# A change to a kernel

A Trainium2 kernel in raw Bass. Each change is traced through the code before it is run; then its result is given, and at the end why.

## The inputs

From the reference program:

~~~python
kernel_name = 'mk_cond_seq_d2_seqx_r4_1e7ce3'
~~~

The reference program's inputs, by name, type and shape:

~~~text
x: float32 [8, 256, 256]
cond_1024: float32 [8, 256]
mask_BxSxSx11_ik0: int32 [8, 256, 256, 11]
L0_cond_W_self: float32 [256, 512]
L0_cond_b_self: float32 [256]
L0_cond_w_bias: float32 [11]
L0_cond_b_bias: float32 []
L0_cond_Wq: float32 [2, 256, 256]
L0_cond_bq: float32 [2, 256]
L0_cond_Wk: float32 [2, 256, 256]
L0_cond_bk: float32 [2, 256]
L0_cond_Wout: float32 [2, 16, 16, 256]
L0_cond_bout: float32 [2, 256]
L1_cond_Wm: float32 [256, 1536]
L1_cond_bm: float32 [1536]
L1_cond_Lam_re: float32 [64]
L1_cond_Lam_im: float32 [64]
L1_cond_B_re: float32 [64, 256]
L1_cond_B_im: float32 [64, 256]
L1_cond_C_re: float32 [256, 64]
L1_cond_C_im: float32 [256, 64]
L1_cond_D_diag: float32 [256]
L1_cond_log_step: float32 [64]
L1_cond_Wc: float32 [256, 512]
L1_cond_bc: float32 [512]
L1_cond_W1: float32 [256, 1024]
L1_cond_b1: float32 [1024]
L1_cond_W2: float32 [1024, 256]
L1_cond_b2: float32 [256]
~~~

## The kernel

This version passes the check below. Parts that the changes do not touch are left out, as marked.

~~~python
from contextlib import ExitStack
import numpy as np
import concourse.bass as bass
from concourse import mybir
F32 = mybir.dt.float32
F32R = mybir.dt.float32r
I32 = mybir.dt.int32
ALU = mybir.AluOpType
ACT = mybir.ActivationFunctionType
AX_X = mybir.AxisListType.X
P = 128
B = 8
N = 256
F = 256
KT = F // P
NT = N // P
# ... lines 17 to 19 left out
M = 20
L = 11
HM = H * M
HB = P // G
CH = 6
CR = CH * M
# ... lines 26 to 28 left out
KV = B * M
GB = 4
GR = GB * M
S = 64
FF = 4 * F
FT = FF // P
# ... lines 35 to 50 left out
C_SIGN = C_TIME + N
# ... lines 52 to 90 left out
def build(nc, dram):
    ctx = ExitStack()
    with ctx:
        def sb(name, shape, dt=F32):
            return ctx.enter_context(nc.sbuf_tensor(name, shape, dt))
        def sem(name):
            return ctx.enter_context(nc.semaphore(name))
        def f32(ap):
            return ap.bitcast(F32)
# ... lines 100 to 103 left out
        gsel_r = sb("gsel_r", [P, GB, CR], F32R)
# ... lines 105 to 109 left out
        w1 = stage[:, 0:2].rearrange("p a (b n) -> p (a b) n", n=FF)
        w2 = stage[:, 2:4].rearrange("p a (b n) -> p (a b) n", n=F)
        wself_h, wself_l = sb("wself_h", [P, KT, F], F32R), sb("wself_l", [P, KT, F], F32R)
        wq_h, wq_l = sb("wq_h", [P, KT, D * F], F32R), sb("wq_l", [P, KT, D * F], F32R)
        gl_h, gl_l = sb("gl_h", [P, FT, N], F32R), sb("gl_l", [P, FT, N], F32R)
        wk_h, wk_l, wout_h, wout_l = (g[:, k * FT // 2:(k + 1) * FT // 2].rearrange("p (k a) n -> p k (a n)", k=KT)
                                      for g in (gl_h, gl_l) for k in range(2))
        w1_h, w1_l = sb("w1_h", [P, KT, FF], F32R), sb("w1_l", [P, KT, FF], F32R)
        w2_h, w2_l = sb("w2_h", [P, FT, F], F32R), sb("w2_l", [P, FT, F], F32R)
        NMOD = 8 * KT
        late = sb("late", [P, KT * NMOD * P])
        wmod = late[:, :].rearrange("p (k n) -> p k n", k=KT)
# ... lines 122 to 124 left out
        condT = sb("condT", [P, KT, P])
        rows = sb("rows", [1, F + D * F])
        small = sb("small", [P, 2 * D * KT + NMOD + FT + 2 * KT])
        bq, bk, bmod, b12 = (small[:, a:b] for a, b in (
            (0, D * KT), (D * KT, 2 * D * KT), (2 * D * KT, 2 * D * KT + NMOD),
            (2 * D * KT + NMOD, 2 * D * KT + NMOD + FT + 2 * KT)))
        lbias = sb("lbias", [P, L + 1])
        wbias, bbias = lbias[:, 0:L], lbias[:, L:L + 1]
        xkv = sb("xkv", [P, KT, KV])
        xkv_h, xkv_l = sb("xkv_h", [P, KT, KV], F32R), sb("xkv_l", [P, KT, KV], F32R)
        nzkv = sb("nzkv", [P, KV], F32R)
# ... lines 136 to 142 stand in the diff
        sc = sb("sc", [P, 40])
        sci = sb("sci", [P, 1], I32)
        bri = sb("bri", [P, 2, F])
        bw = sb("bw", [P, 2, F])
        bt = sb("bt", [P, 3, F])
        bwT = sb("bwT", [P, KT, 2, P])
        cri = sb("cri", [P, 2, F])
        cw = sb("cw", [P, 2, F])
# ... lines 151 to 155 left out
        xT = sb("xT", [P, KT, N])
        x = sb("x", [P, NT, F])
        adj = sb("adj", [P, NT * D * M, L], I32)
        x_h, x_l = sb("x_h", [P, KT, N], F32R), sb("x_l", [P, KT, N], F32R)
# ... lines 160 to 197 left out
        sign = const[:, C_SIGN:C_SIGN + 1]
        fh, fl = v(6), v(7)
        kr, ki, kis, krs = v(23), v(24), v(26), v(27)
        tb = [v[:, k] for v in (res, y2_kept, uT) for k in range(2)]
        ps = ctx.enter_context(nc.psum_tensor("ps", [P, 8, 512], F32))
        ROWS, FEAT, SCORE, PROB, B6, B7 = 0, 1, 2, 4, 6, 7
        VO = PROB, B7
        def bank(n, *dims):
            size = int(np.prod(dims))
            return ps[:, n, 0:size] if len(dims) == 1 else ps[:, n, 0:size].rearrange(
                "p (a b) -> p a b", a=dims[0])
        s_const, s_wselfq, s_rows, s_small, s_lam, s_bri, s_cri, s_wmod = (sem(n) for n in (
            "const_loaded", "wselfq_loaded", "rows_loaded", "small_loaded", "lam_loaded", "b_loaded",
            "c_loaded", "wmod_loaded"))
# ... lines 212 to 214 left out
        high = sem("high_parts")
        low, low_mlp = sem("low_parts"), sem("low_parts_mlp")
        at = {n: k + 1 for k, n in enumerate(split_order)}
        parts = {"wself": (wself, wself_h, wself_l), "xkv": (xkv, xkv_h, xkv_l), "wk": (wk, wk_h, wk_l),
                 "wq": (wq, wq_h, wq_l), "wout": (wout, wout_h, wout_l), "w1": (w1, w1_h, w1_l),
                 "w2": (w2, w2_h, w2_l)}
        cleared, consts_r, cond_ready, qw_ready, kv_sums, nzkv_ready = (sem(n) for n in (
# ... lines 222 to 224 left out
        vo_ready, vo_hs, vo_ls, vo_spread, vo_copied = (sem(n) for n in (
            "vo_ready", "vo_h_ready", "vo_l_ready", "vo_spread", "vo_copied"))
        mod_ready, mod_copied, params_step = sem("mod_ready"), sem("mod_copied"), sem("params_ready")
        s5_step, turns, rot_ready, bw_ready, cw_ready, bwt_ready, bwt_copied = (sem(n) for n in (
            "s5_step", "turns_ready", "rot_ready", "bw_ready", "cw_ready", "bwt_ready", "bwt_copied"))
        tables_step, weights_step = sem("tables_step"), sem("weights_step")
        turn_parts, b_scales = sem("turn_parts_ready"), sem("b_scales_ready")
        s_xT, s_x, s_adj, s_out = (sem(n) for n in ("xT_loaded", "x_loaded", "adj_loaded", "out_stored"))
        x_high, x_low = sem("x_high"), sem("x_low")
# ... lines 234 to 242 left out
        pt_ready, pt_copied, attended, y_ready = (sem(n) for n in (
# ... lines 244 to 254 left out
        ff_ready, ff_copied, fft_ready, res_ready = (sem(n) for n in (
            "ff_ready", "ff_copied", "fft_ready", "res_ready"))
        block = ctx.enter_context(nc.Block())
        GIVEN = 1
        def waited(eng, signal, value):
            if not (isinstance(value, int) and value <= 0):
                eng.wait_ge(signal, value)
        def stepper(eng, chain):
            count = {}
            def step(ins, signal=chain):
                count[signal.name] = count.get(signal.name, 0) + 1
                ins.then_inc(signal, 1)
# ... lines 267 to 273 stand in the diff
            turn(None, None, B - 1, B - 2)
            turn(None, None, None, B - 1)
        @block.sync
        def _(sp):
            def load_xT(u):
                waited(sp, x_low, u)
                sp.dma_start(xT[:], dram["xT"][bass.ds(u, 1)].rearrange("b p k n -> (b p) k n")).then_inc(s_xT, 16)
            def load_adj(u):
                waited(sp, counted, u)
                waited(sp, label_floats, u)
                sp.dma_start(adj[:], dram["adj"][bass.ds(u, 1)].rearrange("b p t l -> (b p) t l")).then_inc(s_adj, 16)
            def load_x(u):
                waited(sp, y_ready, u)
# ... lines 287 to 297 left out
            for name in ("wk", "wq"):
                sp.dma_start(parts[name][0][:], dram[name]).then_inc(loaded[name], 16)
# ... lines 300 to 325 left out
        def _(pool):
# ... lines 327 to 341 left out
            def x_parts(u):
                pool.wait_ge(x_high, u + 1)
                pool.tensor_tensor(x_l[:], xT[:], f32(x_h[:]), ALU.subtract).then_inc(x_low, 1)
            def label_weights(u):
                pool.wait_ge(label_floats, u + 1)
                pool.tensor_tensor(weighed[:], weighed[:], wbias[:].unsqueeze(1).broadcast_to([P, NT * D * M, L]),
                                   ALU.mult).then_inc(label_weighed, 1)
            def key_blocks(u):
                waited(pool, scored, NT * u)
                keys = kh[:, :, bass.ds(u * M, M)]
                pool.tensor_tensor(kbd[:], keys.unsqueeze(2).broadcast_to([P, D * KT, HB, M]),
                                   const[:, C_KMASK:C_KMASK + HB].unsqueeze(1).unsqueeze(3)
# ... lines 354 to 359 stand in the diff
                                   ALU.mult).then_inc(vbd_ready, 1)
            def probabilities(u, t):
                pool.wait_ge(inverted, NT * u + t + 1)
                pool.tensor_tensor(soft[:, t], soft[:, t], srec[:, t].unsqueeze(2).broadcast_to([P, D * H, M]),
                                   ALU.mult).then_inc(probs_ready, 1)
            def rstd_of(u, k):
                pool.wait_ge(mv_s[k], NT * u + NT)
                pool.tensor_tensor(veps[:, k], mv[:, k, :, 1], eps[:], ALU.add).then_inc(veps_s[k], 1)
                pool.wait_ge(veps_s[k], u + 1)
                pool.tensor_tensor(rstd[:, k], veps[:, k], half[:], ALU.pow).then_inc(rstd_s[k], 1)
                pool.wait_ge(rstd_s[k], u + 1)
                pool.tensor_tensor(mrs[:, k], mv[:, k, :, 0], rstd[:, k], ALU.mult).then_inc(mrs_s[k], 1)
            def take_s5_params(u):
                waited(pool, a_ready, KT * u)
                pool.tensor_copy(cur_a[:], par_a[:, bass.ds(u, 1), :].rearrange("p b k -> p (b k)")).then_inc(cur_a_s, 1)
            def take_mlp_params(u):
                waited(pool, m_ready, KT * u)
                pool.tensor_copy(cur_f[:], par_f[:, bass.ds(u, 1), 0:4].rearrange("p b k -> p (b k)")).then_inc(cur_f_s, 1)
            def take_gate(u):
                pool.wait_ge(ff_copied, KT * (GIVEN + u))
                pool.tensor_copy(cur_g[:], par_f[:, bass.ds(u, 1), 4:8].rearrange("p b k -> p (b k)")).then_inc(cur_g_s, 1)
            def skip_term(u):
# ... lines 382 to 397 stand in the diff
                if ub is not None:
# ... lines 399 to 407 stand in the diff
                    rstd_of(ub, 1)
                if un is not None:
                    x_parts(un)
                if ua is not None:
                    rstd_of(ua, 0)
# ... lines 413 to 425 left out
            for part in (PI2_H, PI2_M, PI2_L):
                step(pool.tensor_scalar(w, n, part, None, ALU.mult))
                step(pool.tensor_tensor(th, th, w, ALU.subtract))
            step(pool.tensor_scalar(r, th, 1.0 / TWO_PI, None, ALU.mult))
            step(pool.tensor_scalar(fh, r, 4096.0, ROUND, ALU.mult, ALU.add))
            step(pool.tensor_scalar(fh, fh, ROUND, 1.0 / 4096, ALU.subtract, ALU.mult))
            step(pool.tensor_tensor(fl, r, fh, ALU.subtract), turn_parts)
            pool.wait_ge(kh_copied, D * KT)
            pool.wait_ge(s_const, 16)
# ... lines 435 to 445 stand in the diff
            step(pool.tensor_tensor(nr, a, cs, ALU.mult))
            step(pool.tensor_scalar(nr, nr, 1.0, None, ALU.subtract))
# ... lines 448 to 450 left out
            step(pool.tensor_tensor(den, den, e, ALU.add))
            step(pool.tensor_tensor(kr, nr, lr, ALU.mult))
            step(pool.tensor_tensor(e, ni, li, ALU.mult))
            step(pool.tensor_tensor(kr, kr, e, ALU.add))
            step(pool.tensor_tensor(ki, ni, lr, ALU.mult))
            step(pool.tensor_tensor(e, nr, li, ALU.mult))
            step(pool.tensor_tensor(ki, ki, e, ALU.subtract))
            step(pool.memset(c2, -1.0))
            step(pool.tensor_tensor(den, den, c2, ALU.pow))
            step(pool.tensor_tensor(kr, kr, den, ALU.mult))
            step(pool.tensor_tensor(ki, ki, den, ALU.mult))
# ... lines 462 to 472 stand in the diff
            def tokens_high(u):
                act.wait_ge(s_xT, 16 * u + 16)
                waited(act, feat_ready, u)
                act.activation(x_h[:], xT[:], ACT.Copy).then_inc(x_high, 1)
            def label_float(u):
                act.wait_ge(s_adj, 16 * u + 16)
                waited(act, label_sums, u)
                act.activation(weighed[:], adj[:], ACT.Copy).then_inc(label_floats, 1)
            def features_high(u):
                act.wait_ge(feat_ready, u + 1)
                act.activation(sf_h[:], bank(FEAT, KT, N), ACT.Copy).then_inc(feat_h, 1)
            def queries(u, d):
                act.wait_ge(q_ready, D * u + d + 1)
                for k in range(KT):
                    act.activation(qT[:, d, k], bank(ROWS + d, KT, N)[:, k], ACT.Identity,
                                   bias=bq[:, d * KT + k:d * KT + k + 1]).then_inc(q_copied, 1)
            def additive(u):
                act.wait_ge(addt_ready, u + 1)
                act.activation(addT[:], bank(PROB + 1, NT, P), ACT.Copy).then_inc(addt_copied, 1)
            def exponentials(u, t):
                act.wait_ge(shifted_s, NT * u + t + 1)
                act.activation(soft[:, t], soft[:, t], ACT.Exp).then_inc(exped, 1)
            def transposed(u, t):
                act.wait_ge(pt_ready, NT * u + t + 1)
                act.activation(pT[0:CR, t], ps[0:CR, PROB:PROB + D, 0:NC * P], ACT.Copy).then_inc(pt_copied, 1)
            def s5_input(u):
                act.wait_ge(lnt_ready[0], u + 1)
                act.wait_ge(cur_a_s, u + 1)
                for k in range(KT):
                    act.activation(uT[:, k], bank(B6, KT, N)[:, k], ACT.Identity, bias=cur_a[:, 2 + k:3 + k],
                                   scale=cur_a[:, k:k + 1]).then_inc(u_ready, 1)
            def mlp_input(u):
                act.wait_ge(lnt_ready[1], u + 1)
                act.wait_ge(cur_f_s, u + 1)
                waited(act, m_ls, u)
                for k in range(KT):
                    act.activation(mt[:, k], bank(B6, KT, N)[:, k], ACT.Identity, bias=cur_f[:, 2 + k:3 + k],
                                   scale=cur_f[:, k:k + 1]).then_inc(m_ready, 1)
            def gelus(u, q):
                if q == 0:
                    act.wait_ge(ff_ready, KT * (GIVEN + u))
                act.wait_ge(h_ready, FT // 2 * u + q + 1)
# ... lines 515 to 517 left out
                act.wait_ge(gelu_s, FT * u + 2 * q + 2)
                act.activation(gl_h[:, 2 * q:2 * q + 2], gl[:, 2 * q:2 * q + 2], ACT.Copy).then_inc(gl_hs, 1)
            def mlp_output(u):
                act.wait_ge(cur_g_s, u + 1)
                for k in range(KT):
# ... lines 523 to 551 stand in the diff
                    label_float(un)
                    tokens_high(un)
# ... lines 554 to 571 stand in the diff
            act.dma_start(small[:], dram["small"]).then_inc(s_small, 16)
            act.dma_start(lbias[:], dram["lbias"].broadcast_to([P, L + 1])).then_inc(s_small, 16)
            high_part("wself")
            high_part("xkv")
            tokens_high(0)
            high_part("wk")
            act.dma_start(bri[:], dram["b_ri"]).then_inc(s_bri, 16)
            act.dma_start(cri[:], dram["c_ri"]).then_inc(s_cri, 16)
            act.wait_ge(skv_ready, 1)
            act.activation(skv_h[:], bank(SCORE, KT, KV), ACT.Copy).then_inc(skv_hs, 1)
# ... lines 582 to 589 left out
            label_float(0)
            high_part("wout")
            queries(0, 0)
            queries(0, 1)
            act.wait_ge(turns, 2)
# ... lines 595 to 618 stand in the diff
            def three(out, wh, wl, xh, xl, first, last):
                pe.matmul(out, wh, xh, start=first, stop=False, skip_group_check=True)
                pe.matmul(out, wh, xl, start=False, stop=False, skip_group_check=True)
                return pe.matmul(out, wl, xh, start=False, stop=last, skip_group_check=True)
            def rowsums(u):
                pe.wait_ge(x_high, u + 1)
                pe.wait_ge(x_low, u + 1)
                waited(pe, q_copied, D * KT * u)
                for k in range(KT):
                    for part in (x_h, x_l):
                        last = pe.matmul(bank(ROWS, N), ones_r[:], part[:, k], start=k == 0 and part is x_h,
                                         stop=k == KT - 1 and part is x_l)
                last.then_inc(row_sums, 1)
            def features(u):
                waited(pe, y_ready, u)
# ... lines 634 to 639 left out
                for f in range(KT):
                    last = pe.matmul(bank(FEAT, KT, N)[:, f], qw[:, f * P:(f + 1) * P], nz[:], start=False,
                                     stop=f == KT - 1, skip_group_check=True)
                last.then_inc(feat_ready, 1)
            def queries(u, d):
# ... lines 645 to 647 left out
                for f in range(KT):
                    cols = slice(d * F + f * P, d * F + (f + 1) * P)
                    for k in range(KT):
                        last = three(bank(ROWS + d, KT, N)[:, f], wq_h[:, k, cols], wq_l[:, k, cols],
                                     sf_h[:, k], sf_l[:, k], k == 0, k == KT - 1)
                last.then_inc(q_ready, 1)
            def additive(u):
                pe.wait_ge(add_ready, 2 * u + 2)
                waited(pe, pt_copied, NT * u)
                for t in range(NT):
                    last = pe.transpose(bank(PROB + 1, NT, P)[:, t], addn[:, t].rearrange("p d m -> p (d m)"), ident)
                last.then_inc(addt_ready, 1)
            def scores(u, t):
# ... lines 661 to 714 left out
            def s5_in(u):
                pe.wait_ge(u_ready, KT * u + KT)
                for s in range(2):
                    for k in range(KT):
                        last = pe.matmul(bank(B6, 2, N)[:, s], bwT[:, k, s], uT[:, k], start=k == 0,
                                         stop=k == KT - 1)
                last.then_inc(bu_ready, 1)
            def s5_out(u):
                pe.wait_ge(cz_s, u + 1)
                for f in range(KT):
                    for s in range(2):
                        last = pe.matmul(bank(B6, KT, N)[:, f], cw[:, s, f * P:(f + 1) * P], cz[:, s],
                                         start=s == 0, stop=s == 1)
                last.then_inc(c_ready, 1)
            def s5_transposes(u):
                pe.wait_ge(a_ready, KT * (u + 1))
                for t in range(NT):
                    for k in range(KT):
                        last = pe.transpose(bank(B6, NT, F)[:, t, k * P:(k + 1) * P],
                                            aT[:, k, t * P:(t + 1) * P], ident)
                last.then_inc(at_ready, 1)
            def mlp_up(u, q):
# ... lines 737 to 741 left out
                if q >= 2:
                    pe.wait_ge(gelu_s, FT * u + 2 * q - 2)
                for j in range(2):
                    cols = slice((2 * q + j) * P, (2 * q + j + 1) * P)
                    for k in range(KT):
                        last = three(bank((PROB, B7)[q % 2], 2, N)[:, j], w1_h[:, k, cols],
                                     w1_l[:, k, cols], m_h[:, k], m_l[:, k], k == 0, k == KT - 1)
                last.then_inc(h_ready, 1)
            def mlp_down(u, q, ua):
                if q == 0 and ua is not None:
                    pe.wait_ge(shifted_s, NT * ua + 1)
                pe.wait_ge(gl_hs, FT // 2 * u + q + 1)
                pe.wait_ge(gl_ls, FT // 2 * u + q + 1)
                for f in range(KT):
                    cols = slice(f * P, (f + 1) * P)
                    for k in (2 * q, 2 * q + 1):
                        last = three(ps[:, SCORE + f, 0:N], w2_h[:, k, cols], w2_l[:, k, cols], gl_h[:, k],
                                     gl_l[:, k], k == 0, k == FT - 1)
                    if q == FT // 2 - 1:
                        last.then_inc(ff_ready, 1)
            def mlp_transposes(u):
                for k in range(KT):
                    pe.wait_ge(ff_copied, KT * (GIVEN + u) + k + 1)
                    for t in range(NT):
# ... lines 766 to 790 stand in the diff
                    s5_out(ub)
                if ua is not None:
# ... lines 793 to 819 stand in the diff
            for k in range(KT):
                pe.matmul(bank(B6, F), condT[:, k], wselfq[:, k], start=k == 0, stop=False)
            pe.wait_ge(s_rows, 16)
            pe.wait_ge(s_const, 16)
            pe.matmul(bank(B6, F), const[0:1, C_ROW:C_ROW + P], rows[:, 0:F], start=False, stop=True)\
                .then_inc(cond_ready, 1)
            pe.wait_ge(high, at["xkv"])
            pe.wait_ge(low, at["xkv"])
            for k in range(KT):
                for part in (xkv_h, xkv_l):
                    last = pe.matmul(bank(B7, KV), ones_r[:], part[:, k], start=k == 0 and part is xkv_h,
                                     stop=k == KT - 1 and part is xkv_l)
            last.then_inc(kv_sums, 1)
            rowsums(0)
            for f in range(KT):
# ... lines 835 to 837 left out
                if f == 0:
                    pe.wait_ge(qw_ready, 3)
                    pe.wait_ge(nzkv_ready, 4)
                last = pe.matmul(out, qw[:, cols], nzkv[:], start=False, stop=True, skip_group_check=True)
            last.then_inc(skv_ready, 1)
            features(0)
            pe.wait_ge(high, at["wk"])
            pe.wait_ge(low, at["wk"])
            pe.wait_ge(skv_hs, 1)
            pe.wait_ge(skv_ls, 1)
            for d in range(D):
                for f in range(KT):
                    cols = slice(d * F + f * P, d * F + (f + 1) * P)
                    for k in range(KT):
                        last = three(bank(SCORE + 1 + d, KT, KV)[:, f], wk_h[:, k, cols], wk_l[:, k, cols],
                                     skv_h[:, k], skv_l[:, k], k == 0, k == KT - 1)
                last.then_inc(kh_ready, 1)
            pe.wait_ge(high, at["wq"])
# ... lines 856 to 881 stand in the diff
            scores(0, 1)
            pe.wait_ge(high, at["wout"])
            pe.wait_ge(low, at["wout"])
            pe.wait_ge(kh_copied, D * KT)
            for g in range(B // GB):
                out, keys = ps[0:GR, VO[g], :], slice(g * GR, (g + 1) * GR)
                for k in range(KT):
# ... lines 889 to 919 stand in the diff
            def nonzero(u):
                dve.wait_ge(row_sums, u + 1)
                dve.tensor_scalar(nz[0:64], ps[0:64, ROWS, 0:N], 0.0, const[0:64, bass.ds(u + C_BSEL, 1)],
                                  ALU.not_equal, ALU.mult).then_inc(nz_ready, 1)
            def features_low(u):
                dve.wait_ge(feat_h, u + 1)
                dve.tensor_tensor(sf_l[:], bank(FEAT, KT, N), f32(sf_h[:]), ALU.subtract).then_inc(feat_l, 1)
            def label_counts(u):
                dve.wait_ge(s_adj, 16 * u + 16)
                dve.tensor_reduce(count[:], adj[:], AX_X, ALU.add).then_inc(counted, 1)
            def label_biases(u):
# ... lines 931 to 933 left out
                dve.tensor_reduce(vbias[:], weighed[:], AX_X, ALU.add).then_inc(label_sums, 1)
# ... lines 935 to 940 left out
                waited(dve, addt_ready, u)
                dve.tensor_copy(addn[:, :, :, 0:M].bitcast(F32R), addv[:]).then_inc(add_ready, 1)
                dve.wait_ge(add_ready, 2 * u + 1)
                dve.tensor_tensor(addn[:, :, :, M:2 * M].bitcast(F32R), addv[:], addn[:, :, :, 0:M],
                                  ALU.subtract).then_inc(add_ready, 1)
            def shift(u, t):
# ... lines 947 to 954 left out
            def sums(u, t):
                dve.wait_ge(exped, NT * u + t + 1)
                dve.tensor_reduce(ssum[:, t], soft[:, t], AX_X, ALU.add).then_inc(summed, 1)
                dve.wait_ge(summed, NT * u + t + 1)
                dve.reciprocal(srec[:, t], ssum[:, t]).then_inc(inverted, 1)
            def residual(u):
                dve.wait_ge(attended, u + 1)
                dve.wait_ge(s_x, 16 * u + 16)
                dve.scalar_tensor_tensor(out=y[:], in0=bank(FEAT, NT, F), scalar=0.0, in1=x[:], op0=ALU.max,
                                         op1=ALU.add).then_inc(y_ready, 1)
            def statistics(u, n):
                v = (y, y2)[n]
                dve.wait_ge((y_ready, y2_ready)[n], u + 1)
                for t in range(NT):
                    dve.bn_stats(st[:, n, t], v[:, t]).then_inc(stats_s[n], 1)
            def aggregate(u, n, op):
                dve.wait_ge(stats_s[n], NT * u + NT)
                op()
                for t in range(NT):
                    dve.bn_aggr(mv[:, n, t], st[:, n, t]).then_inc(mv_s[n], 1)
            def normalize(u, n):
                v = (y, y2)[n]
                dve.wait_ge(mrs_s[n], u + 1)
                for t in range(NT):
                    dve.tensor_scalar(ln[:, n, t], v[:, t], rstd[:, n, t:t + 1], mrs[:, n, t:t + 1],
                                      ALU.mult, ALU.subtract).then_inc(ln_s[n], 1)
            def scan(u):
# ... lines 982 to 991 left out
            def gated(u):
                dve.wait_ge(c_ready, u + 1)
                dve.wait_ge(gdu_ready, u + 1)
                for k in range(KT):
                    dve.scalar_tensor_tensor(out=aT[:, k], in0=bank(B6, KT, N)[:, k], scalar=cur_a[:, 4 + k:5 + k],
                                             in1=gdu[:, k], op0=ALU.mult, op1=ALU.add).then_inc(a_ready, 1)
            def s5_residual(u):
                dve.wait_ge(at_ready, u + 1)
                waited(dve, y2_copied, u)
                dve.tensor_tensor(y2[:], bank(B6, NT, F), y[:], ALU.add).then_inc(y2_ready, 1)
            def mlp_high(u):
                dve.wait_ge(m_ready, KT * u + KT)
                waited(dve, h_ready, FT // 2 * u)
                dve.tensor_copy(m_h[:], mt[:]).then_inc(m_hs, 1)
            def mlp_low(u):
                dve.wait_ge(m_hs, u + 1)
                dve.tensor_tensor(m_l[:], mt[:], f32(m_h[:]), ALU.subtract).then_inc(m_ls, 1)
            def gelu_low(u, q):
                dve.wait_ge(gl_hs, FT // 2 * u + q + 1)
                two = slice(2 * q, 2 * q + 2)
                dve.tensor_tensor(gl_l[:, two], gl[:, two], f32(gl_h[:, two]), ALU.subtract).then_inc(gl_ls, 1)
            def result(u):
                dve.wait_ge(fft_ready, u + 1)
                dve.wait_ge(s_out, 16 * (GIVEN + u))
                dve.tensor_tensor(res[:], bank(B7, NT, F), y2_kept[:], ALU.add).then_inc(res_ready, 1)
            def turn(un, ua, ub, uc):
                if ua is not None:
# ... lines 1019 to 1035 stand in the diff
                    gated(ub)
# ... lines 1037 to 1044 stand in the diff
                    aggregate(ub, 1, lambda: None if ua is None else sums(ua, 1))
                    normalize(ub, 1)
                if un is not None:
# ... lines 1048 to 1063 stand in the diff
                dve.tensor_tensor(part_l[:], whole[:], f32(part_h[:]), ALU.subtract).then_inc(low, 1)
            low_part("wself")
            low_part("xkv")
            dve.wait_ge(x_high, 1)
            dve.tensor_tensor(x_l[:], xT[:], f32(x_h[:]), ALU.subtract).then_inc(x_low, 1)
            dve.wait_ge(cond_ready, 1)
            dve.tensor_copy(qw[:], bank(B6, F)).then_inc(qw_ready, 1)
            dve.wait_ge(qw_ready, 1)
            for r in (32, 96):
                dve.tensor_tensor(qw[r:r + 32], ps[r:r + 32, B6, 0:F], f32(qw[r:r + 32]), ALU.subtract)\
                    .then_inc(qw_ready, 1)
# ... lines 1075 to 1087 left out
            dve.tensor_tensor(skv_l[:], bank(SCORE, KT, KV), f32(skv_h[:]), ALU.subtract).then_inc(skv_ls, 1)
# ... lines 1089 to 1107 left out
            dve.tensor_copy(rep_r[:].rearrange("p d k -> p (d k)"), const[:, C_REP:C_REP + D * HM]).then_inc(consts_r, 1)
# ... lines 1109 to 1111 left out
            dve.tensor_copy(gsel_r[:].rearrange("p b k -> p (b k)"), const[:, C_GSEL:C_GSEL + GB * CR])\
                .then_inc(consts_r, 1)
            shift(0, 0)
            shift(0, 1)
            for g in range(B // GB):
                sums(0, g)
                dve.wait_ge(vo_hs, g + 1)
# ... lines 1119 to 1124 stand in the diff
                              ALU.add).then_inc(mod_copied, 1)
            dve.wait_ge(mod_copied, 1)
            shift_a, scale_a, gate_a, shift_f, scale_f, gate_f, scale_c, shift_c = (
# ... lines 1128 to 1134 left out
            step(dve.tensor_tensor(pa[3], gate_a, per_feature(FT + KT), ALU.mult))
            step(dve.tensor_scalar(pt[:, 0], scale_f, 1.0, None, ALU.add))
            step(dve.tensor_scalar(pt[:, 1], scale_c, 1.0, None, ALU.add))
            step(dve.tensor_tensor(pf[0], pt[:, 0], pt[:, 1], ALU.mult))
            step(dve.tensor_tensor(pt[:, 2], shift_c, pt[:, 0], ALU.mult))
# ... lines 1140 to 1160 stand in the diff
           L1_cond_Lam_re, L1_cond_Lam_im, L1_cond_B_re, L1_cond_B_im, L1_cond_C_re, L1_cond_C_im,
           L1_cond_D_diag, L1_cond_log_step, L1_cond_Wc, L1_cond_bc, L1_cond_W1, L1_cond_b1, L1_cond_W2,
           L1_cond_b2):
# ... lines 1164 to 1209 left out
~~~

## The check

Each version is built for the chip and then run in the instruction-level simulator with its race detector on. The run must end, and the outputs must be finite and agree with the reference within bounds. A version can fail by a data race, a semaphore race, a deadlock, NaN or inf, wrong values, a read of memory that it has not written, or a refusal by the build. The simulator fills memory that was never written with NaN and refuses most reads of bytes that still belong to an earlier tile.

## Change 1, to the kernel above

~~~diff
--- before.py
+++ after.py
@@ -136,7 +136,7 @@
         qw = sb("qw", [P, F], F32R)
         skv_h, skv_l = sb("skv_h", [P, KT, KV], F32R), sb("skv_l", [P, KT, KV], F32R)
         kh = sb("kh", [P, D * KT, KV])
-        vo_h, vo_l = (w2_l[:, k * FT // 2:(k + 1) * FT // 2].rearrange("p (g a) n -> p g (a n)", g=B // GB)
+        vo_h, vo_l = (gl_h[:, k * FT // 2:(k + 1) * FT // 2].rearrange("p (g a) n -> p g (a n)", g=B // GB)
                       for k in range(2))
         vo_all = sb("vo_all", [P, B, D * F])
         lam = sb("lam", [P, 3])
@@ -267,7 +267,6 @@
                 eng.wait_ge(signal, count[signal.name])
             return step
         def all_turns(eng, turn):
-            turn(2, 1, 0, None)
             with eng.Fori(0, B - 3) as i:
                 turn(i + 3, i + 2, i + 1, i)
             turn(None, B - 1, B - 2, B - 3)
@@ -354,6 +353,7 @@
                                    .broadcast_to([P, D * KT, HB, M]), ALU.mult).then_inc(kbd_ready, 1)
             def value_blocks(u):
                 waited(pool, attended, u)
+                pool.wait_ge(vo_copied, u + 1)
                 pool.tensor_tensor(vbd[0:CR, :, :], vo_all[0:CR, bass.ds(u, 1), :]
                                    .rearrange("p b (d f) -> p (b d) f", d=D),
                                    const[0:CR, C_VMASK:C_VMASK + F].unsqueeze(1).broadcast_to([CR, D, F]),
@@ -382,16 +382,11 @@
                 pool.wait_ge(u_ready, KT * u + KT)
                 pool.tensor_tensor(gdu[:], uT[:], cur_a[:, 6:6 + KT].unsqueeze(2).broadcast_to([P, KT, N]), ALU.mult)\
                     .then_inc(gdu_ready, 1)
-            def mlp_low_part(name):
-                whole, part_h, part_l = parts[name]
-                pool.wait_ge(high, at[name])
-                pool.tensor_tensor(part_l[:], whole[:], f32(part_h[:]), ALU.subtract).then_inc(low_mlp, 1)
             def turn(un, ua, ub, uc):
                 if ub is not None:
                     take_s5_params(ub)
                     take_mlp_params(ub)
-                if uc is not None:
-                    take_gate(uc)
+                take_gate(uc)
                 if ua is not None:
                     label_weights(ua)
                     key_blocks(ua)
@@ -399,9 +394,6 @@
                     skip_term(ub)
                 if ua is not None:
                     value_blocks(ua)
-                if uc is None:
-                    mlp_low_part("w2")
-                if ua is not None:
                     probabilities(ua, 0)
                     probabilities(ua, 1)
                 if ub is not None:
@@ -435,11 +427,12 @@
             key_blocks(0)
             pool.wait_ge(s_small, 16 * 2)
             label_weights(0)
-            pool.wait_ge(vo_copied, 1)
+            pool.wait_ge(high, at["w1"])
+            pool.tensor_tensor(w1_l[:], w1[:], f32(w1_h[:]), ALU.subtract).then_inc(low_mlp, 1)
+            probabilities(0, 0)
+            probabilities(0, 1)
             pool.wait_ge(s_const_late, 16)
             value_blocks(0)
-            probabilities(0, 0)
-            probabilities(0, 1)
             pool.wait_ge(rot_ready, 2)
             cs, sn = rot[:, 0, 1:2], rot[:, 1, 1:2]
             nr, ni, den, e, c2 = v(20), v(21), v(22), v(25), v(28)
@@ -462,11 +455,19 @@
             step(pool.tensor_tensor(kis, ki, sign, ALU.mult))
             step(pool.tensor_tensor(krs, kr, sign, ALU.mult))
             step(pool.tensor_scalar(krs, krs, -1.0, None, ALU.mult), b_scales)
-            mlp_low_part("w1")
             rstd_of(0, 0)
-            x_parts(1)
-            pool.wait_ge(vo_copied, B)
+            label_weights(1)
+            key_blocks(1)
+            value_blocks(1)
             pool.wait_ge(params_step, 11)
+            take_s5_params(0)
+            take_mlp_params(0)
+            skip_term(0)
+            probabilities(1, 0)
+            probabilities(1, 1)
+            rstd_of(0, 1)
+            x_parts(2)
+            rstd_of(1, 0)
             all_turns(pool, turn)
         @block.scalar
         def _(act):
@@ -523,29 +524,28 @@
                     act.wait_ge(ff_ready, KT * (GIVEN + u) + k + 1)
                     act.activation(ffT[:, k], ps[:, SCORE + k, 0:N], ACT.Identity, bias=cur_g[:, 2 + k:3 + k],
                                    scale=cur_g[:, k:k + 1]).then_inc(ff_copied, 1)
+            def copy_values(b):
+                act.wait_ge(vo_spread, b + 1)
+                act.activation(vo_all[0:CR, b], ps[0:CR, B7, :], ACT.Copy).then_inc(vo_copied, 1)
             def keep_y2(u):
                 act.wait_ge(y2_ready, u + 1)
                 act.wait_ge(res_ready, GIVEN + u)
                 act.activation(y2_kept[:], y2[:], ACT.Copy).then_inc(y2_copied, 1)
             def turn(un, ua, ub, uc):
-                if uc is not None:
-                    gelus(uc, 0)
+                if ua is None and ub is not None:
+                    s5_input(ub)
+                gelus(uc, 0)
                 if ua is not None:
                     features_high(ua)
-                if ub is not None:
                     s5_input(ub)
-                if uc is None:
-                    high_part("w2")
-                else:
-                    gelus(uc, 1)
-                    keep_y2(uc)
+                gelus(uc, 1)
+                keep_y2(uc)
                 if ua is not None:
                     queries(ua, 0)
                     queries(ua, 1)
                     additive(ua)
-                if uc is not None:
-                    gelus(uc, 2)
-                    gelus(uc, 3)
+                gelus(uc, 2)
+                gelus(uc, 3)
                 if ua is not None:
                     exponentials(ua, 0)
                 if un is not None:
@@ -554,18 +554,15 @@
                 if ua is not None:
                     exponentials(ua, 1)
                     transposed(ua, 0)
+                mlp_output(uc)
+                if ua is not None:
                     transposed(ua, 1)
                 if ub is not None:
                     mlp_input(ub)
-                if uc is not None:
-                    mlp_output(uc)
             def high_part(name):
                 whole, part_h, _ = parts[name]
                 act.wait_ge(loaded[name], 16)
                 act.activation(part_h[:], whole[:], ACT.Copy).then_inc(high, 1)
-            def copy_values(b):
-                act.wait_ge(vo_spread, b + 1)
-                act.activation(vo_all[0:CR, b], ps[0:CR, (B7, B6)[b % 2], :], ACT.Copy).then_inc(vo_copied, 1)
             act.dma_start(wselfq[:], dram["wselfq"]).then_inc(s_wselfq, 16)
             act.dma_start(condT[:], dram["condT"]).then_inc(s_cond, 16)
             act.dma_start(rows[:], dram["rows"]).then_inc(s_rows, 16)
@@ -595,24 +592,39 @@
             for k in range(2):
                 act.activation(rot[:, k], tb[4 + k], ACT.Sin, scale=SIN_SCALE).then_inc(rot_ready, 1)
             additive(0)
+            high_part("w1")
             exponentials(0, 0)
             exponentials(0, 1)
             for g in range(B // GB):
                 act.wait_ge(vo_ready, g + 1)
                 act.activation(vo_h[0:GR, g], ps[0:GR, VO[g], :], ACT.Copy).then_inc(vo_hs, 1)
             copy_values(0)
-            high_part("w1")
             transposed(0, 0)
             transposed(0, 1)
-            copy_values(1)
-            copy_values(2)
-            copy_values(3)
             tokens_high(1)
             label_float(1)
+            copy_values(1)
+            high_part("w2")
+            features_high(1)
             act.wait_ge(bwt_ready, 1)
-            act.activation(bwT[:].rearrange("p k s q -> p (k s q)"), ps[:, 7, :], ACT.Copy).then_inc(bwt_copied, 1)
-            for b in range(4, B):
-                copy_values(b)
+            act.activation(bwT[:].rearrange("p k s q -> p (k s q)"), ps[:, PROB, :], ACT.Copy).then_inc(bwt_copied, 1)
+            queries(1, 0)
+            queries(1, 1)
+            additive(1)
+            s5_input(0)
+            copy_values(2)
+            exponentials(1, 0)
+            copy_values(3)
+            exponentials(1, 1)
+            label_float(2)
+            tokens_high(2)
+            copy_values(4)
+            transposed(1, 0)
+            copy_values(5)
+            transposed(1, 1)
+            copy_values(6)
+            mlp_input(0)
+            copy_values(7)
             all_turns(act, turn)
         @block.tensor
         def _(pe):
@@ -766,25 +778,36 @@
                         last = pe.transpose(bank(B7, NT, F)[:, t, k * P:(k + 1) * P],
                                             ffT[:, k, t * P:(t + 1) * P], ident)
                 last.then_inc(fft_ready, 1)
+            def spread(b):
+                if b == 0:
+                    pe.wait_ge(consts_r, 3)
+                    pe.wait_ge(vo_hs, B // GB)
+                    pe.wait_ge(vo_ls, B // GB)
+                waited(pe, vo_copied, b)
+                out = ps[0:CR, B7, :]
+                pe.matmul(out, gsel_r[0:GR, b % GB], vo_h[0:GR, b // GB], start=True, stop=False)
+                pe.matmul(out, gsel_r[0:GR, b % GB], vo_l[0:GR, b // GB], start=False, stop=True)\
+                    .then_inc(vo_spread, 1)
             def turn(un, ua, ub, uc):
-                if uc is not None:
-                    mlp_up(uc, 0)
                 if ua is not None:
                     rowsums(ua)
+                mlp_up(uc, 0)
+                if ua is not None:
                     features(ua)
+                    mlp_up(uc, 1)
                 if ub is not None:
                     ln_transposes(ub, 0)
-                if uc is not None:
-                    mlp_up(uc, 1)
-                if ub is not None:
-                    s5_in(ub)
                 if ua is not None:
                     queries(ua, 0)
                     queries(ua, 1)
+                    s5_in(ub)
                     additive(ua)
-                if uc is not None:
-                    mlp_up(uc, 2)
-                    mlp_up(uc, 3)
+                else:
+                    mlp_up(uc, 1)
+                    if ub is not None:
+                        s5_in(ub)
+                mlp_up(uc, 2)
+                mlp_up(uc, 3)
                 if ua is not None:
                     scores(ua, 0)
                 if ub is not None:
@@ -793,27 +816,28 @@
                     scores(ua, 1)
                 if ub is not None:
                     s5_transposes(ub)
-                if uc is not None:
-                    mlp_down(uc, 0, ua)
-                    mlp_down(uc, 1, ua)
+                mlp_down(uc, 0, ua)
+                mlp_down(uc, 1, ua)
                 if ua is not None:
                     own_features(ua)
                     prob_transposes(ua, 0)
-                if uc is not None:
-                    mlp_down(uc, 2, ua)
+                mlp_down(uc, 2, ua)
+                mlp_down(uc, 3, ua)
                 if ua is not None:
                     prob_transposes(ua, 1)
                     attend(ua, 0)
+                mlp_transposes(uc)
                 if ub is not None:
                     ln_transposes(ub, 1)
                 if ua is not None:
                     attend(ua, 1)
-                if uc is not None:
-                    mlp_down(uc, 3, ua)
-                    mlp_transposes(uc)
-                else:
-                    pe.wait_ge(high, at["w2"])
-                    pe.wait_ge(low_mlp, 2)
+            def modulations(tiles):
+                for j in tiles:
+                    for k in range(KT):
+                        last = pe.matmul(bank(B6, NMOD, B)[:, j], wmod[:, k, j * P:(j + 1) * P],
+                                         condT[:, k, 0:B], start=k == 0, stop=k == KT - 1, skip_group_check=True)
+                if j == NMOD - 1:
+                    last.then_inc(mod_ready, 1)
             pe.wait_ge(cleared, 4)
             pe.wait_ge(s_cond, 16)
             pe.wait_ge(s_wselfq, 16)
@@ -856,26 +880,9 @@
             pe.wait_ge(low, at["wq"])
             queries(0, 0)
             queries(0, 1)
-            def spread(b):
-                if b == 0:
-                    pe.wait_ge(consts_r, 3)
-                    pe.wait_ge(vo_hs, B // GB)
-                    pe.wait_ge(vo_ls, B // GB)
-                if b >= 2:
-                    pe.wait_ge(vo_copied, b - 1)
-                if b == 1:
-                    pe.wait_ge(mod_copied, 1)
-                out = ps[0:CR, (B7, B6)[b % 2], :]
-                pe.matmul(out, gsel_r[0:GR, b % GB], vo_h[0:GR, b // GB], start=True, stop=False)
-                pe.matmul(out, gsel_r[0:GR, b % GB], vo_l[0:GR, b // GB], start=False, stop=True)\
-                    .then_inc(vo_spread, 1)
-            def modulations(tiles):
-                for j in tiles:
-                    for k in range(KT):
-                        last = pe.matmul(bank(B6, NMOD, B)[:, j], wmod[:, k, j * P:(j + 1) * P],
-                                         condT[:, k, 0:B], start=k == 0, stop=k == KT - 1, skip_group_check=True)
-                if j == NMOD - 1:
-                    last.then_inc(mod_ready, 1)
+            pe.wait_ge(s_wmod, 16)
+            pe.wait_ge(qw_ready, 3)
+            modulations(range(0, NMOD // 2))
             additive(0)
             pe.wait_ge(consts_r, 2)
             scores(0, 0)
@@ -889,31 +896,49 @@
                     three(out, skv_h[:, k, keys], skv_l[:, k, keys], wout_h[:, k], wout_l[:, k], k == 0, False)
                 pe.matmul(out, const[0:1, C_ONE:C_ONE + GR], rows[:, F:F + D * F], start=False, stop=True,
                           skip_group_check=True).then_inc(vo_ready, 1)
-            pe.wait_ge(s_wmod, 16)
-            pe.wait_ge(qw_ready, 3)
-            modulations(range(0, NMOD // 2))
             own_features(0)
             spread(0)
             prob_transposes(0, 0)
+            prob_transposes(0, 1)
+            attend(0, 0)
+            attend(0, 1)
+            spread(1)
+            rowsums(1)
+            features(1)
             modulations(range(NMOD // 2, NMOD))
-            prob_transposes(0, 1)
-            spread(1)
-            attend(0, 0)
-            spread(2)
-            attend(0, 1)
-            spread(3)
             pe.wait_ge(bw_ready, 2)
-            pe.wait_ge(vo_copied, 4)
+            pe.wait_ge(pt_copied, NT)
             for k in range(KT):
                 for s in range(2):
-                    last = pe.transpose(ps[:, B7, (2 * k + s) * P:(2 * k + s + 1) * P], bw[:, s, k * P:(k + 1) * P],
+                    last = pe.transpose(ps[:, PROB, (2 * k + s) * P:(2 * k + s + 1) * P], bw[:, s, k * P:(k + 1) * P],
                                         ident)
             last.then_inc(bwt_ready, 1)
+            queries(1, 0)
+            queries(1, 1)
+            additive(1)
+            pe.wait_ge(mod_copied, 1)
+            ln_transposes(0, 0)
+            spread(2)
+            scores(1, 0)
             pe.wait_ge(bwt_copied, 1)
-            for b in range(4, B):
-                spread(b)
-            pe.wait_ge(vo_copied, B)
+            s5_in(0)
+            spread(3)
+            scores(1, 1)
             pe.wait_ge(cw_ready, 2)
+            s5_out(0)
+            spread(4)
+            own_features(1)
+            prob_transposes(1, 0)
+            s5_transposes(0)
+            spread(5)
+            prob_transposes(1, 1)
+            attend(1, 0)
+            spread(6)
+            ln_transposes(0, 1)
+            attend(1, 1)
+            spread(7)
+            pe.wait_ge(high, at["w2"])
+            pe.wait_ge(low_mlp, 2)
             all_turns(pe, turn)
         @block.vector
         def _(dve):
@@ -1019,17 +1044,14 @@
                     nonzero(ua)
                 if ub is not None:
                     normalize(ub, 0)
-                if uc is not None:
-                    gelu_low(uc, 0)
+                gelu_low(uc, 0)
                 if ua is not None:
                     features_low(ua)
                     label_biases(ua)
-                if uc is not None:
-                    gelu_low(uc, 1)
+                gelu_low(uc, 1)
                 if ub is not None:
                     scan(ub)
-                if uc is not None:
-                    gelu_low(uc, 2)
+                gelu_low(uc, 2)
                 if ua is not None:
                     shift(ua, 0)
                 if ub is not None:
@@ -1037,8 +1059,7 @@
                 if ua is not None:
                     sums(ua, 0)
                     shift(ua, 1)
-                if uc is not None:
-                    gelu_low(uc, 3)
+                gelu_low(uc, 3)
                 if ub is not None:
                     s5_residual(ub)
                     statistics(ub, 1)
@@ -1048,16 +1069,13 @@
                     label_counts(un)
                 if ub is not None:
                     mlp_high(ub)
-                if ua is not None:
+                    mlp_low(ub)
+                if ua is None:
+                    result(uc)
+                else:
                     residual(ua)
                     statistics(ua, 0)
-                if ub is not None:
-                    if ua is None:
-                        mlp_low(ub)
-                    else:
-                        aggregate(ua, 0, lambda: mlp_low(ub))
-                if uc is not None:
-                    result(uc)
+                    aggregate(ua, 0, lambda: result(uc))
             def low_part(name):
                 whole, part_h, part_l = parts[name]
                 dve.wait_ge(high, at[name])
@@ -1119,6 +1137,27 @@
                 dve.tensor_tensor(vo_l[0:GR, g], ps[0:GR, VO[g], :], f32(vo_h[0:GR, g]), ALU.subtract)\
                     .then_inc(vo_ls, 1)
             label_counts(1)
+            dve.wait_ge(x_high, 2)
+            dve.tensor_tensor(x_l[:], xT[:], f32(x_h[:]), ALU.subtract).then_inc(x_low, 1)
+            residual(0)
+            statistics(0, 0)
+            aggregate(0, 0, lambda: None)
+            nonzero(1)
+            step = stepper(dve, weights_step)
+            dve.wait_ge(b_scales, 1)
+            dve.wait_ge(s_bri, 16)
+            step(dve.tensor_scalar(bt[:, 0], bri[:, 0], kr, None, ALU.mult))
+            step(dve.tensor_scalar(bt[:, 1], bri[:, 1], kis, None, ALU.mult))
+            step(dve.tensor_tensor(bw[:, 0], bt[:, 0], bt[:, 1], ALU.add), bw_ready)
+            step(dve.tensor_scalar(bt[:, 2], bri[:, 0], ki, None, ALU.mult))
+            step(dve.tensor_scalar(bt[:, 1], bri[:, 1], krs, None, ALU.mult))
+            step(dve.tensor_tensor(bw[:, 1], bt[:, 2], bt[:, 1], ALU.add), bw_ready)
+            dve.wait_ge(s_cri, 16)
+            step(dve.tensor_scalar(cw[:, 0], cri[:, 0], sign, -2.0, ALU.mult, ALU.mult), cw_ready)
+            step(dve.tensor_scalar(cw[:, 1], cri[:, 1], -2.0, None, ALU.mult), cw_ready)
+            features_low(1)
+            normalize(0, 0)
+            label_biases(1)
             step = stepper(dve, params_step)
             dve.wait_ge(mod_ready, 1)
             dve.tensor_tensor(mod[:], bank(B6, NMOD, B), bmod[:].unsqueeze(2).broadcast_to([P, NMOD, B]),
@@ -1140,21 +1179,22 @@
             step(dve.tensor_tensor(pf[1], pt[:, 2], shift_f, ALU.add))
             step(dve.tensor_copy(pf[2], gate_f))
             step(dve.tensor_tensor(pf[3], gate_f, per_feature(FT), ALU.mult))
-            step = stepper(dve, weights_step)
-            dve.wait_ge(b_scales, 1)
-            dve.wait_ge(s_bri, 16)
-            step(dve.tensor_scalar(bt[:, 0], bri[:, 0], kr, None, ALU.mult))
-            step(dve.tensor_scalar(bt[:, 1], bri[:, 1], kis, None, ALU.mult))
-            step(dve.tensor_tensor(bw[:, 0], bt[:, 0], bt[:, 1], ALU.add), bw_ready)
-            step(dve.tensor_scalar(bt[:, 2], bri[:, 0], ki, None, ALU.mult))
-            step(dve.tensor_scalar(bt[:, 1], bri[:, 1], krs, None, ALU.mult))
-            step(dve.tensor_tensor(bw[:, 1], bt[:, 2], bt[:, 1], ALU.add), bw_ready)
-            dve.wait_ge(s_cri, 16)
-            step(dve.tensor_scalar(cw[:, 0], cri[:, 0], sign, -2.0, ALU.mult, ALU.mult), cw_ready)
-            step(dve.tensor_scalar(cw[:, 1], cri[:, 1], -2.0, None, ALU.mult), cw_ready)
-            residual(0)
-            statistics(0, 0)
-            aggregate(0, 0, lambda: None)
+            shift(1, 0)
+            scan(0)
+            sums(1, 0)
+            shift(1, 1)
+            gated(0)
+            s5_residual(0)
+            statistics(0, 1)
+            aggregate(0, 1, lambda: sums(1, 1))
+            normalize(0, 1)
+            label_counts(2)
+            dve.wait_ge(high, at["w2"])
+            dve.tensor_tensor(w2_l[:], w2[:], f32(w2_h[:]), ALU.subtract).then_inc(low_mlp, 1)
+            mlp_high(0)
+            residual(1)
+            statistics(1, 0)
+            aggregate(1, 0, lambda: mlp_low(0))
             all_turns(dve, turn)
 def kernel(x, cond_1024, mask_BxSxSx11_ik0, L0_cond_W_self, L0_cond_b_self, L0_cond_w_bias, L0_cond_b_bias,
            L0_cond_Wq, L0_cond_bq, L0_cond_Wk, L0_cond_bk, L0_cond_Wout, L0_cond_bout, L1_cond_Wm, L1_cond_bm,
~~~

### Trace

1. The hunks in order.
 - `vo_h, vo_l` move from `w2_l` to the two halves of `gl_h`.
 - `all_turns` loses `turn(2, 1, 0, None)`.
 - Pool: `value_blocks` gains `wait_ge(vo_copied, u + 1)`; `mlp_low_part` goes; `w1_l` is made in the prologue; the work of the removed turn is written out.
 - Scalar: `copy_values` reads only B7. `high_part("w1")`, `high_part("w2")` and copies 1 to 7 are spread through unit 1's work, and `mlp_output` moves.
 - Tensor: `spread` uses only B7 and waits `vo_copied >= b`. `turn` is reordered, `bwT` transposes go to bank 4, and `pe.wait_ge(vo_copied, B)` disappears.
 - Vector: `x_l` of unit 1, the B/C weights, `w2_l` and the former turn are inlined; `result` goes into `aggregate`.

2. Does the new home of `vo_h/vo_l` overwrite live data? The generator gives `wk_h, wk_l` = the halves of `gl_h`, and `wout_h, wout_l` = those of `gl_l`. PE's last reads of `wk_*` feed `kh_ready`, ahead of the `wout` products that increment `vo_ready`. Scalar writes `vo_h` only after `vo_ready`, and Vector writes `vo_l` after `vo_hs`. PE matmuls complete in program order, as the Trainium skill's TensorE page states, so the old reads are finished. At the other end, `gelus(0, 0)` writes `gl_h` after `copy_values(7)` on Scalar, which waits `vo_spread >= 8`. Both ends close.

3. Are the turn indices complete? The prologue now does ua=1, ub=0, un=2. The loop then gives (3,2,1,0), a middle (5,4,3,2), and (7,6,5,4); the tail gives (None,7,6,5), (None,None,7,6), (None,None,None,7). Every `uc` is an integer or loop value, so removing `if uc is not None` is sound.

4. Do the split counts hold? The `high` order remains wself, xkv, wk, wq (in left-out lines), wout, w1, w2. `low_mlp` is raised once by Pool and once by Vector, and PE waits for 2, so both are needed whichever is first. Vector's increment also follows `b_scales`, which Pool raises after its `w1_l`. No ambiguous wait appears. The SP lines for the w1/w2 loads are left out.

5. Can unit 1's x split race? Vector's `x_l` write waits `x_high >= 2`. That comes from `tokens_high(1)`, which waits `feat_ready >= 1`, so unit 0's reads of `x_l` are done. Pool's `x_parts(2)` waits for `x_high >= 3`, whose input load waits `x_low >= 2`. The increments are ordered.

6. B6 and modulations: the first half follows `qw_ready >= 3`, and nothing else writes B6 before the second half. Vector reads the bank after `mod_ready`; PE waits `mod_copied >= 1` before `ln_transposes(0, 0)`. This closes.

7. Bank 4: `vo` group 0 is read before `vo_ls >= 2`, which `spread(0)` awaits. The `bwT` transposes wait `pt_copied >= 2`. Scalar's copy gives `bwt_copied`, awaited before `s5_in(0)` and hence before `prob_transposes(1, 0)`. `mlp_up(0, 0)` later reuses bank 4. Its input comes through `mlp_input(0)`, which follows `transposed(1, 1)` on Scalar, whose queue is strict FIFO.

8. Is there a deadlock in the prologue?
 - `attend(0, *)` needs `value_blocks(0)`, which needs `vo_copied >= 1`: `copy_values(0)` precedes `transposed(0, 0)`.
 - `spread(2)` needs copy 1, ahead of `features_high(1)`.
 - `spread(3)` needs copy 2, just after `s5_input(0)`; its `cur_a_s` comes from Pool after `params_step >= 11`, and `lnt_ready` from PE before `spread(2)`.
 - Copy 3 follows `exponentials(1, 0)`, whose scores precede `s5_in(0)`.
 - Copies 4, 5 and 6 match spreads 4, 5 and 6.
 - `mlp_input(0)` needs `ln_transposes(0, 1)`, which precedes `spread(7)`, which needs copy 6.
 - Pool's `value_blocks(1)` needs copy 1 and `attended >= 1`; `rstd_of(0, 1)` needs unit 0's second statistics, not anything later.

 No cycle closes in the printed lines.

9. Rowsums moved ahead of `mlp_up(uc, 0)`. For u=2 it waits `x_low >= 3`, from `x_parts(2)`, which follows `probabilities(1, 1)` on Pool. That waits `inverted >= 4`, hence follows Vector's `shift(1, 1)`. It also waits `q_copied >= 8`. The bank 0 reuse closes.

10. B7 now. Each reuse by `spread(b)` waits `vo_copied >= b`; `spread(7)` waits 7. Then `copy_values(7)` on Scalar waits `vo_spread >= 8`, reads `ps[0:CR, B7, :]`, and raises `vo_copied` to 8. The next B7 writer is `mlp_up(0, 1)`, through `bank((PROB, B7)[q % 2], 2, N)`: all 512 columns of bank 7. Which wait puts that read before this write?

11. PE after `spread(7)`:
 - `high >= at["w2"]`: Scalar raised it before copy 2.
 - `low_mlp >= 2`: Vector's `w2_l`, with no dependence on copy 7.
 - `rowsums(2)`: `x_high`, `x_low` and `q_copied`, all from Scalar work before copy 7 or from Pool work not dependent on it.
 - `mlp_up(0, 0)`: its operands `m_h, m_l` come from `mlp_input(0)`, which stands before copy 7 on Scalar.
 - `features(2)`: `y_ready` and the `nz` made from `row_sums`, neither dependent on copy 7.
 - `mlp_up(0, 1)`: the printed `gelu_s` wait applies only for `q >= 2`.

 Pool's new `vo_copied >= u + 1` asks 3 for u=2 and does not gate these PE instructions. The tensor queue formerly had `pe.wait_ge(vo_copied, B)` here, and that line is gone.

12. Lines 737 to 741 at the head of `mlp_up` are left out. Its ordinary steady-state B7 predecessor is Vector's `result`, counted by `res_ready` with a given first value. No printed increment of that or any MLP chain follows copy 7 before trip 0. Thus no printed edge orders the Scalar read of B7 against the PE write. The Trainium skill's PSUM page makes two different engines on one bank and quadrant a collision, and asks for a semaphore by bank and quadrant.

13. Could timing hide it? `mlp_low(0)` runs on Vector after `residual(1)` and the statistics, so copy 7 would often finish first. Duration is not an edge: a happens-before check would still see it.

14. The rest of the steady turn: `mlp_output(uc)` precedes `transposed(ua, 1)` and needs `mlp_down(uc, 3)`, which now precedes `prob_transposes(ua, 1)`. `result(uc)` follows `mlp_transposes` without a cycle. In the tail with ua None, `s5_input(ub)` first needs only `ln_transposes`, after `mlp_up(uc, 0)`, which fills without Scalar. These close.

15. The aliasing, counts and queue orders hold as far as printed. The one open access is `copy_values(7)` reading B7 against `mlp_up(0, 1)` writing it, after the removal of the final `vo_copied` wait. The forecast is a data race on bank 7; the hidden head of `mlp_up` is the main uncertainty.

Verdict before the run: it fails with a data race (chance of passing: 37 in 100).

### Result

The version failed with a data race.

~~~text
PsumBankConflict: PSUM bank conflict (core 0): PE WRITE(ps) and the earlier Activation READ(ps) both use PSUM bank 7, partitions 0-31, and nothing orders them: the earlier instruction is Activation instruction #62 and engine PE is only synchronized with Activation instructions through #61.
Prior Instruction I-583 : ACT Activation wait:S[vo_spread]>=8 out=[dt.float32@vo_all_set+3584:[[4096, 120], [1, 512]]] in=[dt.float32@ps_set+3584:[[4096, 120], [1, 512]], 0, 1, 0] func=ActivationFunctionType.Copy  update:S[vo_copied]++1
Current Instruction I-1257 :  PE Matmult wait:S[res_ready]>=R[PE_tmp_1224] out=[dt.float32@ps_set+3584:[[4096, 128], [1, 256]]] in=[dt.float32r@m_h_set:[[512, 128], [1, 256]], dt.float32r@w1_h_set+256:[[2048, 128], [1, 128]]] start_tensor_calc=True stop_tensor_calc=False tile_size=(128, 128) tile_position=(0, 0) 
~~~

## Trying a fix

Steps 10 to 12 found it: I-583 is `copy_values(7)`, Activation #62, and I-1257 is the bank 7 write of `mlp_up(0, 1)`, with PE synchronized only through #61. Its `res_ready` wait does not cover that read; `vo_copied >= B` must return before `all_turns`.

~~~diff
--- before.py
+++ after.py
@@ -940,4 +940,5 @@
             pe.wait_ge(high, at["w2"])
             pe.wait_ge(low_mlp, 2)
+            pe.wait_ge(vo_copied, B)
             all_turns(pe, turn)
         @block.vector
~~~

The eighth `vo_copied` increment comes from the bank 7 read itself, so every MLP write follows it. Copy 7 needs `mlp_input(0)` and `spread(7)`, whose tensor work is already queued ahead of the new wait, so no cycle appears. Only Scalar raises the count, in order, and it ends at 8. The remaining risk is a second fault in the reordered loop or tail, which the first run did not reach. Chance of passing: 85 in 100.

The patched version passed the check.

The run confirms that the wait closes the bank 7 race and that loop and tail hold; the patched version was not run on a chip. It cures the fault. It orders more than bank 7 needs: `rowsums(2)`, `mlp_up(0, 0)` and `features(2)` now follow copy 7. A wait before each `mlp_up(uc, 1)` would spare these; that was not run. "Which the first run did not reach" is false of the loop: `mlp_up(0, 1)` is in trip 0.

## Why change 1 failed

The deciding rule is on the Trainium skill's PSUM page: two engines on one bank and quadrant need a semaphore between them. Before the change, `pe.wait_ge(vo_copied, B)` ahead of `all_turns` supplied it. By that page an overlap on a chip would raise `PSUM_COLLISION` and mostly spoil the read. Whether these two would overlap there was not tried: Vector's `residual(1)`, `statistics(1, 0)` and `mlp_low(0)` run ahead of the PE write, but none of them waits for copy 7.

The trace in hindsight. The forecast was right. Steps 10 to 12 decided it, and the patched version bears them out. Step 14 is false where it says "`s5_input(ub)` first needs only `ln_transposes`": it also has `act.wait_ge(cur_a_s, u + 1)`, met by Pool's `take_s5_params(ub)`; the finding does not depend on it. Step 1 is false in placing `high_part("w1")` in unit 1's work: it stands in unit 0's, between `additive(0)` and `exponentials(0, 0)`; nothing later in the trace uses that. Step 12 rested on the left-out head of `mlp_up`; the message settles that doubt by printing the matmul's wait and how far PE is synchronized. Step 8 is false where it says that `rstd_of(0, 1)` needs "not anything later" than unit 0's second statistics: its `mv_s` count comes from `aggregate(0, 1, lambda: sums(1, 1))`, which runs `op()`, here `sums(1, 1)`, before `bn_aggr`, so it also needs `exponentials(1, 1)`. No cycle follows from that, and the patched version ran to its end. Step 4 rested on left-out loads, and step 8 covered printed lines only. The trace named no second fault, and the patched version showed none.

To carry over. When a prologue is interleaved with the first loop turn and an end-of-prologue semaphore wait disappears, take the last access, reads included, to each PSUM bank and quadrant that two engines share, and look for a wait on the engine that uses it next that covers that access, directly or through a chain, not merely an instruction just before it.
